# A change to a kernel

A Trainium2 kernel in Tile. Each change is traced through the code before it is run; then its result is given, and at the end why.

## The inputs

From the reference program:

~~~python
kernel_name = 'mk_flamingo_gated_d2_seqx_r4_4506b8'
~~~

The reference program's inputs, by name, type and shape:

~~~text
x: float32 [8, 512, 256]
ctx_512: float32 [8, 512, 128]
g_xattn: float32 [2]
g_ffn: float32 [2]
L0_xattn_Wk: float32 [256, 256]
L0_xattn_bk: float32 [256]
L0_xattn_Wq: float32 [256, 256]
L0_xattn_bq: float32 [256]
L0_xattn_Wv: float32 [256, 256]
L0_xattn_bv: float32 [256]
L0_xattn_Wck: float32 [128, 256]
L0_xattn_bck: float32 [256]
L0_xattn_Wcq: float32 [256, 256]
L0_xattn_bcq: float32 [256]
L0_xattn_Wcv: float32 [128, 256]
L0_xattn_bcv: float32 [256]
L0_xattn_Wp: float32 [256, 256]
L0_xattn_bp: float32 [256]
L0_ffn_W1: float32 [1024, 256]
L0_ffn_b1: float32 [1024]
L0_ffn_W2: float32 [256, 1024]
L0_ffn_b2: float32 [256]
L1_xattn_ln1_g: float32 [256]
L1_xattn_ln1_b: float32 [256]
L1_xattn_ln2_g: float32 [256]
L1_xattn_ln2_b: float32 [256]
L1_xattn_a1_wq: float32 [16, 256, 32]
L1_xattn_a1_wk: float32 [16, 256, 32]
L1_xattn_a1_wv: float32 [16, 256, 32]
L1_xattn_a1_li1_w: float32 [512, 256]
L1_xattn_a1_li1_b: float32 [256]
L1_xattn_a1_lnx_g: float32 [256]
L1_xattn_a1_lnx_b: float32 [256]
L1_xattn_a1_lny_g: float32 [256]
L1_xattn_a1_lny_b: float32 [256]
L1_xattn_a1_ln3_g: float32 [256]
L1_xattn_a1_ln3_b: float32 [256]
L1_xattn_a1_li2_w: float32 [256, 1024]
L1_xattn_a1_li2_b: float32 [1024]
L1_xattn_a1_li3_w: float32 [1024, 256]
L1_xattn_a1_li3_b: float32 [256]
L1_xattn_a2_wq: float32 [16, 256, 32]
L1_xattn_a2_wk: float32 [16, 128, 32]
L1_xattn_a2_wv: float32 [16, 128, 32]
L1_xattn_a2_li1_w: float32 [512, 256]
L1_xattn_a2_li1_b: float32 [256]
L1_xattn_a2_lnx_g: float32 [256]
L1_xattn_a2_lnx_b: float32 [256]
L1_xattn_a2_lny_g: float32 [128]
L1_xattn_a2_lny_b: float32 [128]
L1_xattn_a2_ln3_g: float32 [256]
L1_xattn_a2_ln3_b: float32 [256]
L1_xattn_a2_li2_w: float32 [256, 1024]
L1_xattn_a2_li2_b: float32 [1024]
L1_xattn_a2_li3_w: float32 [1024, 256]
L1_xattn_a2_li3_b: float32 [256]
L1_ffn_w1: float32 [1024, 256]
L1_ffn_conv_w: float32 [1024, 1, 3]
L1_ffn_conv_b: float32 [1024]
L1_ffn_w2: float32 [256, 1024]
~~~

## The kernel

This version passes the check below. Parts that the changes do not touch are left out, as marked.

~~~python
from contextlib import ExitStack
import concourse.bass as bass
import concourse.tile as tile
from concourse import mybir, bass_isa
from concourse.masks import make_identity
from concourse._compat import with_exitstack
F32 = mybir.dt.float32
BF16 = mybir.dt.bfloat16
AF = mybir.ActivationFunctionType
ALU = mybir.AluOpType
AX = mybir.AxisListType
PSUM = bass.MemoryType.PSUM
P = 128
B, T, C, CC = 8, 512, 256, 128
H = 16
NT = T // P
NB = B * NT
FF = 1024
NF = FF // P
# ... lines 20 to 25 stand in the diff
    ("a1_ln3_g", 2), ("a1_ln3_b", 2), ("a1_li2_b", 8),
    ("a2_lnx_g", 2), ("a2_lnx_b", 2), ("a2_lny_g", 1), ("a2_lny_b", 1),
    ("a2_ln3_g", 2), ("a2_ln3_b", 2), ("a2_li2_b", 8),
    ("conv_w", 24), ("conv_b", 8),
]
_ROWS_0 = ["bv", "bcv", "bp", "b2"]
_ROWS_1 = ["ln1_g", "ln1_b", "ln2_g", "ln2_b", "a1_li1_b", "a1_li3_b", "a2_li1_b", "a2_li3_b"]
_W_0 = [("wck", 512), ("wk", 1024), ("wcv", 256), ("wv", 512), ("wq", 1024), ("wcq", 1024), ("wp", 512)]
_W_A1 = [("wv", 1024), ("wq", 1024), ("wk", 1024), ("li1", 1024), ("li2", 2048), ("li3", 2048)]
_W_A2 = [("wk", 512), ("wv", 512), ("wq", 1024), ("li1", 1024), ("li2", 2048), ("li3", 2048)]
def _places(spec):
    at, out = 0, {}
    for name, n in spec:
        out[name] = (at, at + n)
        at += n
    return out, at
# ... lines 42 to 53 stand in the diff
        nc.scalar.dma_start(self.cols, ins["cols"])
        self.gate = keep.tile([P, 4], F32, name="gate")
        nc.scalar.dma_start(self.gate, ins["gates"].partition_broadcast(P))
        nc.scalar.activation(self.gate, self.gate, AF.Tanh)
        self.rows0 = keep.tile([P, len(_ROWS_0), C], F32, name="rows0")
        nc.scalar.dma_start(self.rows0, ins["rows0"].partition_broadcast(P))
        self.ident = keep.tile([P, P], F32, name="ident")
        make_identity(nc, self.ident)
        self.cmask = keep.tile([P, P], F32, name="cmask")
        nc.gpsimd.memset(self.cmask, 0.0)
        nc.gpsimd.affine_select(
            out=self.cmask, in_=self.cmask, compare_op=ALU.is_ge, fill=NEG,
            base=0, pattern=[[-1, P]], channel_multiplier=1,
        )
        self.mhalf = keep.tile([P, NT], F32, name="mhalf")
        nc.vector.memset(self.mhalf, -0.5)
        self.magic = keep.tile([P, 1], F32, name="magic")
        nc.vector.memset(self.magic, MAGIC)
# ... lines 72 to 77 stand in the diff
    def col(self, name, i=0):
        a = self.col_at[name][0] + i
        return self.cols[:, a : a + 1]
    def row0(self, name):
        return self.rows0[:, _ROWS_0.index(name), :]
    def bank(self):
        return self.m1.tile([P, T], F32, tag="m1", name="ps1")
    def ln_stats(self, x, mv, rstd):
        nc = self.nc
        n = x.shape[1]
        st = self.small.tile([P, NT, 6], F32, tag="bnst", name="bnst")
        ve = self.small.tile([P, NT], F32, tag="ve", name="ve")
        for i in range(n):
            nc.vector.bn_stats(st[:, i, :], x[:, i, :])
            nc.vector.bn_aggr(mv[:, i, :], st[:, i, :])
        nc.gpsimd.tensor_scalar(ve[:, :n], mv[:, :, 1], EPS, None, ALU.add)
        nc.gpsimd.tensor_tensor(rstd, ve[:, :n], self.mhalf[:, :n], ALU.pow)
    def ln(self, x, out):
        mv = self.small.tile([P, NT, 2], F32, tag="mv", name="mv")
        rstd = self.small.tile([P, NT], F32, tag="rstd", name="rstd")
        self.ln_stats(x, mv, rstd)
        self.normalize(x, out, mv, rstd)
    def normalize(self, x, out, mv, rstd):
        for i in range(x.shape[1]):
            self.nc.vector.tensor_scalar(
                out[:, i, :], x[:, i, :], mv[:, i, 0:1], rstd[:, i : i + 1],
                ALU.subtract, ALU.mult,
            )
    def transposed(self, z, evacuate):
        for c in range(z.shape[2] // P):
            ps = self.bank()
# ... lines 109 to 112 left out
            evacuate(c, ps)
    def project(self, w, xT, lo, n):
        ps = self.bank()
        nch = xT.shape[1]
        for c in range(nch):
            self.nc.tensor.matmul(
                ps[:n, :], w[:, c, lo : lo + n], xT[:, c, :], start=(c == 0), stop=(c == nch - 1)
            )
        return ps
    def attend(self, QT, KT, V, D, mode):
        nc, small = self.nc, self.small
        causal, strict = mode == "causal", mode == "strict"
        ov = self.bank()[:, : NT * 4 * D].rearrange("p (q j d) -> p q j d", q=NT, j=4)
        sums = small.tile([P, NT, 4], F32, tag="sums", name="sums")
        nmax = small.tile([P, NT, 4], F32, tag="nmax", name="nmax")
        for qt in range(NT):
            nk = (qt + 1) * P if causal else T
            blocks = range(qt + 1) if causal else range(qt, NT) if strict else range(NT)
            diag = slice(qt * P, (qt + 1) * P)
            for jp in range(2):
                ps = self.st.tile([P, 2, T], F32, tag="st", name="ps_s")
# ... lines 134 to 147 left out
                for jj in range(2):
                    j = 2 * jp + jj
                    nc.scalar.activation(
                        pe[:, jj, :nk], ps[:, jj, :nk], AF.Exp,
                        bias=nmax[:, qt, j : j + 1], accum_out=sums[:, qt, j : j + 1],
                    )
                if strict:
                    nc.gpsimd.affine_select(
                        out=pe[:, :, diag], in_=pe[:, :, diag], compare_op=ALU.is_gt, fill=0.0,
                        base=0, pattern=[[0, 2], [1, P]], channel_multiplier=-1,
                    )
                for jj in range(2):
# ... lines 160 to 165 left out
                    pt = self.work.tile([P, T], F32, tag="pt", name="pt", bufs=4)
# ... lines 167 to 179 left out
    def layer0_xattn(self, w8pool):
        nc, tc, ins = self.nc, self.tc, self.ins
        with (
            tc.tile_pool(name="w0", bufs=1) as wpool,
            tc.tile_pool(name="stage0", bufs=2) as stage,
# ... lines 185 to 208 left out
                xnT = work.tile([P, 2, T], F32, tag="xnT", name="xnT")
# ... lines 210 to 229 left out
                        QT = work.tile([P, T], F32, tag="QT", name="QT", bufs=4)
                        KT = work.tile([P, T], F32, tag="KT", name="KT", bufs=4)
# ... lines 232 to 272 left out
        nc, small = self.nc, self.small
# ... lines 274 to 280 left out
        sc, rs, lo, hi = one("sc"), one("rs"), one("lo"), one("hi")
# ... lines 282 to 293 left out
        nc, small = self.nc, self.small
        n = src.shape[1]
        w = stage.tile([P, n], F32, tag="wst", name=f"{name}_f")
# ... lines 297 to 310 left out
        nc.scalar.activation(w, w, AF.Identity, scale=rs, bias=self.magic)
# ... lines 312 to 314 left out
    def layer0_ffn(self):
        nc, tc, ins, small = self.nc, self.tc, self.ins, self.small
        with tc.tile_pool(name="w1", bufs=1) as wpool, tc.tile_pool(name="work1", bufs=2) as work:
# ... lines 318 to 327 left out
            with tc.tile_pool(name="hbuf", bufs=1) as hbuf:
                hT = hbuf.tile([P, B, NF, T], F32, name="hT")
# ... lines 330 to 380 left out
    def heads(self, pre, w, xnT, ynT, vt, mode):
        nc, work = self.nc, self.work
        o = work.tile([P, NT, 2 * C], F32, tag="o", name="o", bufs=1)
        for g in range(4):
            QT = work.tile([P, T], F32, tag="QT", name="QT", bufs=2)
            KT = work.tile([P, T], F32, tag="KT", name="KT", bufs=2)
            nc.scalar.mul(QT, self.project(w["wq"], xnT, g * P, P), 32.0 ** -0.5)
            nc.vector.tensor_copy(KT, self.project(w["wk"], ynT, g * P, P))
            ov, rec = self.attend(
                QT, KT, lambda kt, j: vt[:, kt, (4 * g + j) * 32 : (4 * g + j + 1) * 32], 32, mode
            )
            nc.vector.tensor_tensor(
                o[:, :, g * P : (g + 1) * P].rearrange("p q (j d) -> p q j d", j=4),
                ov, rec, ALU.mult,
            )
        oT = work.tile([P, 4, T], F32, tag="hT", name="oT", bufs=1)
        self.transposed(o, lambda c, ps: nc.scalar.copy(oT[:, c, :], ps))
        return oT
    def new_recs(self, pool):
        pass
    def close_recs(self, layer):
        pass
    def block(self, pre, w, xres, yT_src, mode, out):
        nc, work = self.nc, self.work
        z = work.tile([P, NT, C], F32, tag="z", name="z", bufs=1)
        self.ln(xres, z)
        xnT = work.tile([P, 2, T], F32, tag="xnT", name="xnT", bufs=1)
        ynT = yT_src
        if ynT is None:
            ynT = work.tile([P, 2, T], F32, tag="ynT", name="ynT", bufs=1)
        def evacuate(c, ps):
            nc.scalar.activation(
                xnT[:, c, :], ps, AF.Identity,
                scale=self.col(f"{pre}_lnx_g", c), bias=self.col(f"{pre}_lnx_b", c),
            )
            if yT_src is None:
                nc.vector.tensor_scalar(
                    ynT[:, c, :], ps, self.col(f"{pre}_lny_g", c), self.col(f"{pre}_lny_b", c),
                    ALU.mult, ALU.add,
                )
        self.transposed(z, evacuate)
        nch = ynT.shape[1]
        vt = work.tile([P, NT, 2 * C], F32, tag="vt", name="vt", bufs=1)
        for kt in range(NT):
# ... lines 425 to 431 left out
        oT = self.heads(pre, w, xnT, ynT, vt, mode)
        xo = work.tile([P, NT, C], F32, tag="xo", name="xo", bufs=1)
        b1, b3 = self.row1v(f"{pre}_li1_b"), self.row1v(f"{pre}_li3_b")
        for qt in range(NT):
# ... lines 436 to 443 left out
        z3 = work.tile([P, NT, C], F32, tag="z", name="z3", bufs=1)
        self.ln(xo, z3)
        x3T = work.tile([P, 2, T], F32, tag="xnT", name="x3T", bufs=1)
# ... lines 447 to 453 left out
        hT = work.tile([P, NF, T], F32, tag="hT", name="hT", bufs=1)
# ... lines 455 to 457 left out
        for qt in range(NT):
# ... lines 459 to 466 left out
    def row1v(self, name):
        return self.rows1[:, _ROWS_1.index(name), :]
# ... lines 469 to 471 left out
        shape = [P, NT, C]
# ... lines 473 to 477 left out
        nc, tc, ins = self.nc, self.tc, self.ins
        with tc.tile_pool(name="w2", bufs=1) as wpool, tc.tile_pool(name="work2", bufs=1) as work:
# ... lines 480 to 492 left out
            self.rows1 = wpool.tile([P, len(_ROWS_1), C], F32, name="rows1")
# ... lines 494 to 496 left out
                ctx = work.tile([P, NT, CC], F32, tag="ctx", name="ctx", bufs=1)
# ... lines 498 to 523 left out
        nc, small = self.nc, self.small
        n = src.shape[1]
        w = stage.tile([P, n], F32, tag="wst", name=f"{name}_f")
        nc.sync.dma_start(w, src)
        m = small.tile([P, 1], F32, tag="wm", name="wm")
        nc.vector.tensor_reduce(m, w, AX.X, ALU.add, apply_absolute_value=True)
# ... lines 530 to 544 left out
        ps = self.bank()
# ... lines 546 to 551 left out
    def layer1_ffn(self):
        nc, tc, ins, small = self.nc, self.tc, self.ins, self.small
        with tc.tile_pool(name="wt", bufs=1) as wpool, tc.tile_pool(name="work3", bufs=2) as work:
            with tc.tile_pool(name="stage3", bufs=2) as stage:
                w1, u1 = self.weights_ternary(wpool, stage, ins["f1_w1"], "t1")
                w2, u2 = self.weights_ternary(wpool, stage, ins["f1_w2"], "t2")
            w1 = w1.rearrange("p (c f) -> p c f", c=2)
            w2 = w2.rearrange("p (f c) -> p f c", f=NF)
# ... lines 560 to 564 left out
            for b in range(B):
                xb = self.x[:, b * NT : (b + 1) * NT, :]
# ... lines 567 to 587 left out
                for f in range(NF):
                    hp = hps[(b * NF + f) % len(hps)]
                    ps = self.project(w1, xq, f * P, P)
                    nc.vector.tensor_tensor(hp[:, 1 : T + 1], ps, ur, ALU.mult)
                    a = work.tile([P, T], F32, tag="a", name="a")
                    nc.scalar.activation(
                        a, hp[:, 0:T], AF.Identity,
                        scale=self.col("conv_w", 3 * f), bias=self.col("conv_b", f),
                    )
                    for k in (1, 2):
                        nc.vector.scalar_tensor_tensor(
                            a, hp[:, k : k + T], self.col("conv_w", 3 * f + k), a,
                            ALU.mult, ALU.add,
# ... lines 601 to 606 left out
                ps = self.bank()
# ... lines 608 to 611 left out
                m = small.tile([P, NT], F32, tag="am", name="am2")
                sc = small.tile([P, NT], F32, tag="asc", name="asc2")
                un = small.tile([P, NT], F32, tag="aun", name="aun2")
# ... lines 615 to 617 left out
                nc.scalar.copy(sr, self.as_row(sc))
                nc.vector.tensor_tensor(
                    h, h, sr.unsqueeze(1).to_broadcast([P, NF, T]), ALU.mult
                )
                hq = work.tile([P, NF, T], BF16, tag="hq", name="hq")
                nc.vector.tensor_scalar(hq, h, MAGIC, MAGIC, ALU.add, ALU.subtract)
                k = small.tile([P, NT], F32, tag="ak", name="ak")
                nc.vector.tensor_scalar(k, un, u2, self.gate[:, 3:4], ALU.mult, ALU.mult)
                for i in range(NT):
                    ps = self.bank()
                    for f in range(NF):
                        nc.tensor.matmul(
                            ps[:, :C], hq[:, f, i * P : (i + 1) * P], w2[:, f, :],
                            start=(f == 0), stop=(f == NF - 1),
                        )
                    o = work.tile([P, C], F32, tag="o", name="o", bufs=3)
                    nc.vector.scalar_tensor_tensor(
                        o, ps[:, :C], k[:, i : i + 1], xb[:, i, :], ALU.mult, ALU.add
# ... lines 636 to 648 stand in the diff
        self.recs = pool.tile([P, B * 8, 16], F32, name="recs")
        self.n_recs = 0
    def next_rec(self):
        r = self.recs[:, self.n_recs, :]
        self.n_recs += 1
        return r
    def close_recs(self, layer):
        nc, e = self.nc, self.ext[:, 2 * layer : 2 * layer + 2]
        assert self.n_recs == B * 8
        nc.vector.tensor_reduce(e[:, 0:1], self.recs, AX.XY, ALU.max)
        nc.vector.tensor_reduce(e[:, 1:2], self.recs, AX.XY, ALU.min, negate=True)
    def flag(self, pool):
        nc = self.nc
        a = pool.tile([P, 4], F32, name="fl_a")
        nc.gpsimd.partition_all_reduce(a, self.ext, P, bass_isa.ReduceOp.max)
        m = pool.tile([P, 2], F32, name="fl_m")
        nc.vector.tensor_tensor(m, a[:, 0:2], a[:, 2:4], ALU.max)
        bad = pool.tile([P, 2], F32, name="fl_b")
        nc.vector.tensor_scalar(bad[:, 0:1], m[:, 0:1], 1e30, None, ALU.is_gt)
# ... lines 668 to 723 stand in the diff
                inst.ins, self.last_pe.ins.name,
                mybir.DependencyInfo(mybir.DependencyClass.NoSync, mybir.DependencyReason.DATA),
                reason="woven order",
            )
        self.last_pe = inst
    def mm(self, out, lhsT, rhs, start=True, stop=True):
        self.pe(self.nc.tensor.matmul(out, lhsT, rhs, start=start, stop=stop, skip_group_check=True))
    def tp(self, out, in_):
        self.pe(self.nc.tensor.transpose(out, in_, self.ident))
    def proj(self, w, xT, lo):
        ps = self.bank()
        nch = xT.shape[1]
# ... lines 736 to 754 stand in the diff
            tc.tile_pool(name="w0", bufs=1) as wpool,
            tc.tile_pool(name="work0", bufs=2) as work,
            tc.tile_pool(name="stage0", bufs=1) as stage,
            tc.tile_pool(name="st0", bufs=3, space=PSUM) as self.st,
            tc.tile_pool(name="ov0", bufs=1, space=PSUM) as self.ovp,
            tc.tile_pool(name="m0", bufs=1, space=PSUM) as self.m1,
        ):
            self.work, self.stage, self.w8pool = work, stage, w8pool
            self.new_recs(wpool)
            self.load0(wpool)
            self.pending = self.last_pe = None
            self.seqs = {}
            self.norm0(0)
            for _ in self.pre0(0):
                pass
            for _ in self.pairs0(0, 0):
                pass
# ... lines 772 to 778 stand in the diff
    def dense0_a(self, b):
        if b + 1 < B:
            self.norm0(b + 1)
        yield from self.pairs0(b, 1)
        if b:
            yield from self.post0(b - 1)
        if b == 1:
            self.w8 = {
                n: self.weights8(self.w8pool, self.stage, self.ins[f"f0_{n}"], n)
                for n in ("w1", "w2")
            }
    def dense0_b(self, b):
        if b + 1 < B:
            yield from self.pre0(b + 1)
            yield from self.pairs0(b + 1, 0)
    def load0(self, wpool):
        nc, ins = self.nc, self.ins
        at, n = _places(_W_0)
        for b in range(1, B):
            nc.gpsimd.dma_start(
                self.x[:, b * NT : (b + 1) * NT, :], ins["x"][b].rearrange("(t p) c -> p t c", p=P)
            )
        self.wqk = {}
        for name in ("wck", "wcq", "wk", "wq"):
            a, e = at[name]
            nch = (e - a) // 512
            raw = self.stage.tile([P, nch, 2, 2, 4, 32], F32, tag="raw", name=f"{name}_raw", bufs=2)
            nc.sync.dma_start(raw.rearrange("p c u e j d -> p (c u e j d)"), ins["w0"][:, a:e])
            w = wpool.tile([P, nch, 2, 4, 2, 16], F32, name=f"{name}_p")
            for c in range(nch):
# ... lines 809 to 812 left out
        for name, nch in (("wcv", 1), ("wv", 2)):
            a, e = at[name]
            w = wpool.tile([P, nch, C], F32, name=f"{name}_t")
            nc.sync.dma_start(w.rearrange("p c f -> p (c f)"), ins["w0"][:, a:e])
            self.wv0[name] = w
        self.qkb = wpool.tile([P, 4, 2], F32, name="qkb")
        a = self.col_at["bq"][0]
        src = ins["cols"][:, a : a + 16].rearrange("p (k u e) -> p k u e", k=4, u=2)
# ... lines 821 to 831 left out
        pt = wpool.tile([P, 32], F32, name="par_t")
# ... lines 833 to 850 left out
        self.vts = [
            [wpool.tile([P, NT, H, 32], F32, name=f"v{s}_{i}") for i in range(2)] for s in range(2)
# ... lines 853 to 855 left out
    def norm0(self, b):
        nc, work = self.nc, self.work
        xb = self.x[:, b * NT : (b + 1) * NT, :]
# ... lines 859 to 865 left out
        self.seqs[b] = dict(ctxT=ctxT, z=z)
    def pre0(self, b):
        nc, work = self.nc, self.work
        q = self.seqs[b]
        ctxT, z = q["ctxT"], q["z"]
        xnT = q["xnT"] = work.tile([P, 2, T], F32, tag="xnT", name="xnT")
        def values(s, src, w, bias):
            vt = self.vts[s][b % 2]
            nch = src.shape[1]
            for k2 in range(NT // 2):
                ps = self.bank()
                for k in range(2):
                    kt = 2 * k2 + k
# ... lines 879 to 898 left out
    def pairs0(self, b, u):
        nc, work = self.nc, self.work
        q = self.seqs[b]
        for s in range(2):
            src = (q["xnT"], q["ctxT"])[s]
            ps = self.proj(self.wqk[("wq", "wcq")[s]], q["xnT"], u * P)
            QT = work.tile([P, T], F32, tag="QT", name="QT", bufs=4)
# ... lines 906 to 910 left out
            KT = [work.tile([P, T], F32, tag="KT", name="KT", bufs=8) for _ in range(2)]
# ... lines 912 to 918 left out
    def steps0(self, b, u):
        nc, work = self.nc, self.work
        q = self.seqs[b]
        st = {}
        def front(e, s, kt):
            QT, KT = q[u, s]
            lo = kt * P if s == 0 else 0
            pss = [self.st.tile([P, 2, T], F32, tag="st", name="ps_s") for _ in range(2)]
            for j in (2, 3, 0, 1):
                r = slice(32 * j, 32 * j + 32)
                self.mm(pss[j // 2][:, j % 2, lo:], KT[e][r, kt * P : (kt + 1) * P], QT[r, lo:])
            pt = work.tile([P, 4, T], F32, tag="pt", name="pt", bufs=3)
            for jp in range(2):
                nc.scalar.activation(pt[:, 2 * jp : 2 * jp + 2, lo:], pss[jp][:, :, lo:], AF.Exp)
            if s == 0:
                diag = pt[:, :, kt * P : (kt + 1) * P]
                nc.gpsimd.affine_select(
                    out=diag, in_=diag, compare_op=ALU.is_ge, fill=0.0,
                    base=0, pattern=[[0, 4], [1, P]], channel_multiplier=-1,
                )
            return lambda: back(e, s, kt, lo, pt)
        def back(e, s, kt, lo, pt):
            g = 2 * u + e
            if kt == 0:
                st["ov"] = self.ovp.tile([P, T], F32, tag="ov", name="ov")
            ov = st["ov"]
            vt = self.vts[s][b % 2]
            for j in (2, 3, 0, 1):
                self.mm(
                    ov[32 * j : 32 * j + 32, lo:], vt[:, kt, 4 * g + j, :], pt[:, j, lo:],
                    kt == 0, kt == NT - 1,
                )
            if kt < NT - 1:
                return
            ot = work.tile([P, 16, 32], F32, tag="ot", name="ot", bufs=2)
            nc.vector.transpose(ot.rearrange("p b d -> p (b d)"), ov)
            rec = self.next_rec()
            nc.vector.reciprocal(rec, ot[:, :, 16])
            recb = rec.unsqueeze(2).to_broadcast([P, 16, 16])
            if e == 0 and s == 0:
                st["yn"] = work.tile([P, 16, 32], F32, tag="yn", name="yn", bufs=2)
            yn = st["yn"][:, :, 16 * e : 16 * e + 16]
            if s == 0:
                nc.vector.tensor_tensor(yn, ot[:, :, 0:16], recb, ALU.mult)
            else:
                yc = work.tile([P, 16, 16], F32, tag="yc", name="yc", bufs=2)
                nc.vector.tensor_tensor(yc, ot[:, :, 0:16], recb, ALU.mult)
                nc.vector.tensor_tensor(yn, yn, yc, ALU.add)
                if e == 1:
                    yT = work.tile([P, T], F32, tag="yT", name="yT", bufs=4)
                    nc.vector.transpose(yT, st["yn"].rearrange("p b d -> p (b d)"))
                    q["yT", u] = yT
        return [
            lambda e=e, s=s, kt=kt: front(e, s, kt)
            for e in range(2) for s in range(2) for kt in range(NT)
        ]
    def post0(self, b):
        nc = self.nc
        q = self.seqs.pop(b)
        xb = self.x[:, b * NT : (b + 1) * NT, :]
        for q2 in range(NT // 2):
            ps = self.bank()
            for k in range(2):
                qt = 2 * q2 + k
                for u in range(2):
                    self.mm(
                        ps[:, k * C : (k + 1) * C], q["yT", u][:, qt * P : (qt + 1) * P],
                        self.wp[:, u, :], u == 0, u == 1,
                    )
            x2 = xb[:, 2 * q2 : 2 * q2 + 2, :]
            nc.vector.scalar_tensor_tensor(
                x2, ps.rearrange("p (k c) -> p k c", k=2), self.gate[:, 0:1], x2, ALU.mult, ALU.add
            )
            yield 1.7
        sl = slice(b * NT, (b + 1) * NT)
        self.ln_stats(xb, self.mv1[:, sl, :], self.rstd1[:, sl])
        for k, op in ((0, ALU.max), (1, ALU.min)):
            e = self.ext1[:, k, sl]
            nc.vector.tensor_reduce(e, xb, AX.X, op)
            nc.vector.tensor_tensor(e, e, self.mv1[:, sl, 0], ALU.subtract)
            nc.vector.tensor_tensor(e, e, self.rstd1[:, sl], ALU.mult)
# ... lines 1000 to 1037 stand in the diff
    if isinstance(k, Fast):
        k.flag(ctx.enter_context(tc.tile_pool(name="flags", bufs=1)))
    k.layer1_ffn()
@with_exitstack
def flamingo_kernel(ctx: ExitStack, tc: tile.TileContext, ins, out):
    nc = tc.nc
    pool = ctx.enter_context(tc.tile_pool(name="flag", bufs=1))
    fast = Fast(tc, ins, out)
    fast.flag_i = pool.tile([1, 1], mybir.dt.int32, name="flag_i")
    run(tc, fast)
    bad = nc.values_load(fast.flag_i[0:1, 0:1])
    with tc.If(bad > 0):
        run(tc, General(tc, ins, out))
def _pack(v):
# ... lines 1052 to 1054 left out
    def chunks(w):
        n = w.shape[0] // P
        return w.reshape(n, P, -1).transpose(1, 0, 2).reshape(P, -1)
    def heads32(w):
        out = np.zeros((*w.shape[:-1], H, 32), f32)
        out[..., :16] = w.reshape(*w.shape[:-1], H, 16)
        return out.reshape(*w.shape[:-1], H * 32)
# ... lines 1062 to 1067 left out
    cols = {
# ... lines 1069 to 1072 left out
    for pre in ("a1", "a2"):
        for n in ("lnx_g", "lnx_b", "lny_g", "lny_b", "ln3_g", "ln3_b", "li2_b"):
            cols[f"{pre}_{n}"] = l1(f"{pre}_{n}")
    packed = []
    for name, n in _COLS:
        if name == "conv_w":
            c = a["L1_ffn_conv_w"].reshape(NF, P, 3).transpose(1, 0, 2).reshape(P, 3 * NF)
        else:
            c = colsof(cols[name])
        assert c.shape == (P, n), (name, c.shape)
# ... lines 1083 to 1110 left out
def kernel(**inputs):
# ... lines 1112 to 1117 left out
    arrays, ins = {}, {}
    for name, a in _pack(inputs).items():
        a = _np.ascontiguousarray(a)
        arrays[f"in_{name}_dram"] = a
        ins[name] = nc.dram_tensor(
# ... lines 1123 to 1129 left out
~~~

## The check

Each version is built for the chip and then run in the instruction-level simulator with its race detector on. The run must end, and the outputs must be finite and agree with the reference within bounds. A version can fail by a data race, a semaphore race, a deadlock, NaN or inf, wrong values, a read of memory that it has not written, or a refusal by the build. The simulator fills memory that was never written with NaN and refuses most reads of bytes that still belong to an earlier tile. Tile gives a tile its slot at its first write; tiles of one tag take their slots in the order in which the code first writes them, while other ready work may be reordered; a deadlock over slots is found when the kernel is built. The race detector takes semaphore waits and drains, with what follows from them, as order. Queue order serves between TensorE's matmuls and transposes, except in the row-tile case below; on another engine it does not order a compute instruction's write after an earlier compute instruction's read, whatever the distance. It also counts as data races, when nothing orders them, two engines on one PSUM bank and 32-partition quadrant, reads included; two matmuls from different row tiles of one tiling mode into one bank and quadrant; and two Pool instructions in which different Q7 cores both read or both write the same 16 partitions, the cores being counted from each operand's start partition. A wait on an engine's compute instruction covers its earlier compute instructions. Most reads of SBUF or PSUM bytes last written under another tensor's name are refused, padding included.

## Change 1, to the kernel above

~~~diff
--- before.py
+++ after.py
@@ -20,6 +20,7 @@
 EPS = 1e-5
 MAGIC = 12582912.0
 NEG = -1.0e30
+WAIT = 4.0
 _COLS = [
     ("bq", 4), ("bk", 4), ("bcq", 4), ("bck", 4), ("b1", 8),
     ("a1_lnx_g", 2), ("a1_lnx_b", 2), ("a1_lny_g", 2), ("a1_lny_b", 2),
@@ -42,12 +43,12 @@
 class General:
     def __init__(self, tc, ins, out):
         self.tc, self.nc, self.ins, self.out = tc, tc.nc, ins, out
-    def setup(self, ctx):
+    def setup(self, ctx, ctx0):
         nc, tc, ins = self.nc, self.tc, self.ins
         keep = ctx.enter_context(tc.tile_pool(name="keep", bufs=1))
         self.small = ctx.enter_context(tc.tile_pool(name="small", bufs=3))
         self.open_psum(ctx)
-        self.x = keep.tile([P, NB, C], F32, name="x")
+        self.x = self.home_of_x(keep, ctx, ctx0).tile([P, NB, C], F32, name="x")
         nc.sync.dma_start(self.x[:, 0:NT, :], ins["x"][0].rearrange("(t p) c -> p t c", p=P))
         self.col_at, ncol = _places(_COLS)
         self.cols = keep.tile([P, ncol], F32, name="cols")
@@ -72,6 +73,8 @@
         self.mv1 = keep.tile([P, NB, 2], F32, name="mv1")
         self.rstd1 = keep.tile([P, NB], F32, name="rstd1")
         self.ext1 = keep.tile([P, 2, NB], F32, name="ext1")
+    def home_of_x(self, keep, ctx, ctx0):
+        return keep
     def open_psum(self, ctx):
         self.st = ctx.enter_context(self.tc.tile_pool(name="st", bufs=2, space=PSUM))
         self.m1 = ctx.enter_context(self.tc.tile_pool(name="m1", bufs=4, space=PSUM))
@@ -636,13 +639,19 @@
                     )
                     nc.sync.dma_start(self.out[b, i * P : (i + 1) * P, :], o)
 class Fast(General):
-    def setup(self, ctx):
-        super().setup(ctx)
+    def setup(self, ctx, ctx0):
+        super().setup(ctx, ctx0)
         nc, tc = self.nc, self.tc
-        keep = ctx.enter_context(tc.tile_pool(name="keep2", bufs=1))
+        keep = self.keep2
+        dram = ctx.enter_context(tc.tile_pool(name="dram", bufs=1, space=bass.MemoryType.DRAM))
+        self.xd = [dram.tile([P, NT, C], F32, name=f"xd{b}") for b in range(B)]
+        self.xd2 = [dram.tile([P, NT, C], F32, name=f"xd2_{b}") for b in range(B)]
         self.ones = keep.tile([P, 32], F32, name="ones")
         nc.vector.memset(self.ones, 1.0)
         self.ext = keep.tile([P, 4], F32, name="ext")
+    def home_of_x(self, keep, ctx, ctx0):
+        self.keep2 = ctx.enter_context(self.tc.tile_pool(name="keep2", bufs=1))
+        return ctx0.enter_context(self.tc.tile_pool(name="x", bufs=1))
     def open_psum(self, ctx):
         pass
     def new_recs(self, pool):
@@ -668,56 +677,6 @@
         nc.vector.tensor_scalar(bad[:, 1:2], m[:, 1:2], -1e-30, None, ALU.is_gt)
         nc.vector.tensor_tensor(bad[:, 0:1], bad[:, 0:1], bad[:, 1:2], ALU.max)
         nc.vector.tensor_copy(self.flag_i, bad[0:1, 0:1])
-    def attend(self, QT, KT, V, mode, sums_apart):
-        nc, work = self.nc, self.work
-        causal, strict = mode == "causal", mode == "strict"
-        ov = self.bank()
-        sm = self.bank() if sums_apart else None
-        order = list(reversed(range(NT))) if strict else list(range(NT))
-        for n, kt in enumerate(order):
-            lo = kt * P if causal else 0
-            diag = slice(kt * P, (kt + 1) * P)
-            pt = work.tile([P, 4, T], F32, tag="pt", name="pt", bufs=3)
-            pss = []
-            for jp in range(2):
-                ps = self.st.tile([P, 2, T], F32, tag="st", name="ps_s")
-                pss.append(ps)
-                for jj in range(2):
-                    r = slice(32 * (2 * jp + jj), 32 * (2 * jp + jj) + 32)
-                    nc.tensor.matmul(ps[:, jj, lo:], KT[r, diag], QT[r, lo:], start=True, stop=True)
-            for jp in range(2):
-                nc.scalar.activation(pt[:, 2 * jp : 2 * jp + 2, lo:], pss[jp][:, :, lo:], AF.Exp)
-            if causal:
-                nc.gpsimd.affine_select(
-                    out=pt[:, :, diag], in_=pt[:, :, diag], compare_op=ALU.is_ge, fill=0.0,
-                    base=0, pattern=[[0, 4], [1, P]], channel_multiplier=-1,
-                )
-                parts = [(lambda j: pt[:, j, lo:], slice(lo, T))]
-            elif strict:
-                dg = work.tile([P, 4, P], F32, tag="dg", name="dg", bufs=2)
-                nc.gpsimd.affine_select(
-                    out=dg, in_=pt[:, :, diag], compare_op=ALU.is_gt, fill=0.0,
-                    base=0, pattern=[[0, 4], [-1, P]], channel_multiplier=1,
-                )
-                parts = [(lambda j: dg[:, j, :], diag)]
-                if kt:
-                    parts.insert(0, (lambda j: pt[:, j, : kt * P], slice(0, kt * P)))
-            else:
-                parts = [(lambda j: pt[:, j, :], slice(0, T))]
-            if sums_apart:
-                for j in range(4):
-                    nc.tensor.matmul(
-                        sm[32 * j : 32 * j + 32, :], self.ones, pt[:, j, :],
-                        start=(n == 0), stop=(n == NT - 1), skip_group_check=True,
-                    )
-            for i, (rhs, cols) in enumerate(parts):
-                for j in range(4):
-                    nc.tensor.matmul(
-                        ov[32 * j : 32 * j + 32, cols], V(kt, j), rhs(j),
-                        start=(n == 0 and i == 0),
-                        stop=(n == NT - 1 and i == len(parts) - 1), skip_group_check=True,
-                    )
-        return ov, sm
     def pe(self, inst):
         if self.last_pe is not None:
             self.tc.add_manual_dep(
@@ -736,19 +695,24 @@
         for c in range(nch):
             self.mm(ps, w[:, c, lo : lo + P], xT[:, c, :], c == 0, c == nch - 1)
         return ps
-    def weave(self, fronts, dense, total):
+    def weave(self, fronts, dense, total, rest_first=False):
         done = 0.0
         for i, front in enumerate(fronts):
             back = front()
+            if rest_first and self.pending is not None:
+                self.flush()
             for cost in dense:
-                done += cost
-                if done >= total * (i + 1) / (len(fronts) - 2):
+                done += WAIT if cost is None else cost
+                if cost is None or done >= total * (i + 1) / (len(fronts) - 2):
                     break
             if self.pending is not None:
-                self.pending()
+                self.flush()
             self.pending = back
         for _ in dense:
             pass
+    def flush(self):
+        self.pending()
+        self.pending = None
     def layer0_xattn(self, w8pool):
         nc, tc = self.nc, self.tc
         with (
@@ -772,7 +736,7 @@
             for b in range(B):
                 self.weave(self.steps0(b, 0), self.dense0_a(b), 15.0)
                 self.weave(self.steps0(b, 1), self.dense0_b(b), 19.0)
-            self.pending()
+            self.flush()
             for _ in self.post0(B - 1):
                 pass
             self.close_recs(0)
@@ -1000,38 +964,346 @@
     def layer0_ffn(self):
         with self.tc.tile_pool(name="m1f", bufs=8, space=PSUM) as self.m1:
             super().layer0_ffn()
+        for b in range(B):
+            self.nc.sync.dma_start(
+                self.xd[b].rearrange("p t c -> p (t c)"),
+                self.x[:, b * NT : (b + 1) * NT, :].rearrange("p t c -> p (t c)"),
+            )
     def layer1_xattn(self):
+        nc, tc = self.nc, self.tc
         with (
-            self.tc.tile_pool(name="st1", bufs=2, space=PSUM) as self.st,
-            self.tc.tile_pool(name="m1a", bufs=4, space=PSUM) as self.m1,
+            tc.tile_pool(name="w2", bufs=1) as wpool,
+            tc.tile_pool(name="wst", bufs=1) as self.wst,
+            tc.tile_pool(name="work2", bufs=1) as work,
+            tc.tile_pool(name="st1", bufs=2, space=PSUM) as self.st,
+            tc.tile_pool(name="ac1", bufs=1, space=PSUM) as self.ovp,
+            tc.tile_pool(name="m1a", bufs=2, space=PSUM) as self.m1,
         ):
-            super().layer1_xattn()
-    def layer1_ffn(self):
-        with self.tc.tile_pool(name="m1g", bufs=8, space=PSUM) as self.m1:
-            super().layer1_ffn()
-    def heads(self, pre, w, xnT, ynT, vt, mode):
-        nc, work = self.nc, self.work
-        oT = work.tile([P, 4, T], F32, tag="hT", name="oT", bufs=1)
-        for g in range(4):
-            QT = work.tile([P, T], F32, tag="QT", name="QT", bufs=2)
-            KT = work.tile([P, T], F32, tag="KT", name="KT", bufs=2)
-            nc.scalar.mul(QT, self.project(w["wq"], xnT, g * P, P), 32.0 ** -0.5)
-            nc.vector.tensor_copy(KT, self.project(w["wk"], ynT, g * P, P))
-            ov, sm = self.attend(
-                QT, KT, lambda kt, j: vt[:, kt, (4 * g + j) * 32 : (4 * g + j + 1) * 32], mode, True
+            self.work = work
+            self.new_recs(wpool)
+            self.last_pe = self.pending = None
+            self.seqs = {b: {} for b in range(B)}
+            self.load1(wpool)
+            for _ in self.pre1(0):
+                pass
+            for p in range(B // 2):
+                b, c = 2 * p, 2 * p + 1
+                if p:
+                    self.slot1(b, 0, self.both(self.mlp1(c - 2, 1), self.pre1(c)), 82.0)
+                else:
+                    self.slot1(b, 0, self.pre1(c), 22.0)
+                self.slot1(c, 0, self.mlp1(b, 0), 72.0)
+                self.slot1(b, 1, self.mlp1(c, 0), 72.0)
+                if c + 1 < B:
+                    self.slot1(c, 1, self.both(self.mlp1(b, 1), self.pre1(c + 1)), 82.0)
+                else:
+                    self.slot1(c, 1, self.mlp1(b, 1), 54.0)
+            self.flush()
+            for _ in self.mlp1(B - 1, 1):
+                pass
+            self.close_recs(1)
+    def slot1(self, b, blk, dense, total):
+        self.weave(self.steps1(b, blk), dense, total, rest_first=True)
+    def both(self, one, two):
+        live = [[one, 0], [two, 0]]
+        while live:
+            for s in list(live):
+                if s[1] and len(live) > 1:
+                    s[1] -= 1
+                    continue
+                try:
+                    cost = next(s[0])
+                except StopIteration:
+                    live.remove(s)
+                    continue
+                if cost is None and len(live) > 1:
+                    s[1] = 2
+                else:
+                    yield cost
+    def load1(self, wpool):
+        nc, ins = self.nc, self.ins
+        self.rows1 = wpool.tile([P, len(_ROWS_1), C], F32, name="rows1")
+        nc.scalar.dma_start(self.rows1, ins["rows1"].partition_broadcast(P))
+        self.w1s = []
+        for pre, spec, nchy in (("a1", _W_A1, 2), ("a2", _W_A2, 1)):
+            at, _ = _places(spec)
+            w = {}
+            for name, nch, ln in (("wq", 2, "lnx"), ("wk", nchy, "lny"), ("wv", nchy, "lny")):
+                a, e = at[name]
+                t = w[name] = wpool.tile([P, nch, 2 * C], F32, name=f"{pre}_{name}")
+                nc.sync.dma_start(t.rearrange("p c f -> p (c f)"), ins[f"w_{pre}"][:, a:e])
+                ps = self.bank()
+                if name == "wv":
+                    for c in range(nch):
+                        self.mm(
+                            ps, self.col(f"{pre}_{ln}_b", c).to_broadcast([P, P]), t[:, c, :],
+                            c == 0, c == nch - 1,
+                        )
+                    bias = wpool.tile([P, 2 * C], F32, name=f"{pre}_{name}_b")
+                    nc.vector.tensor_copy(bias, ps)
+                else:
+                    for g in range(4):
+                        for c in range(nch):
+                            self.mm(
+                                ps[:, g : g + 1], t[:, c, g * P : (g + 1) * P],
+                                self.col(f"{pre}_{ln}_b", c), c == 0, c == nch - 1,
+                            )
+                    bias = wpool.tile([P, 4], F32, name=f"{pre}_{name}_b")
+                    s = 32.0 ** -0.5 if name == "wq" else 1.0
+                    nc.vector.tensor_scalar(bias, ps[:, 0:4], s, None, ALU.mult)
+                w[name + "_b"] = bias
+                for c in range(nch):
+                    nc.vector.tensor_scalar(
+                        t[:, c, :], t[:, c, :], self.col(f"{pre}_{ln}_g", c), None, ALU.mult
+                    )
+            self.w1s.append(w)
+        self.wl = {}
+        for name in ("li1", "li2", "li3"):
+            self.next_weight(name, 0)
+    def next_weight(self, name, blk):
+        spec, pre = ((_W_A1, "a1"), (_W_A2, "a2"))[blk]
+        a, e = _places(spec)[0][name]
+        nch = {"li1": 4, "li2": 2, "li3": NF}[name]
+        t = self.wst.tile([P, nch, (e - a) // nch], F32, tag=name, name=name)
+        self.nc.sync.dma_start(t.rearrange("p c f -> p (c f)"), self.ins[f"w_{pre}"][:, a:e])
+        self.wl[name] = t
+    def after(self, name, b, blk):
+        if (b, blk) == (B - 1, 1):
+            return
+        nxt = (1 - blk if b % 2 else blk)
+        self.next_weight(name, nxt)
+    def transpose1(self, z, evacuate):
+        for c in range(z.shape[2] // P):
+            ps = self.bank()
+            for i in range(NT):
+                self.tp(ps[:, i * P : (i + 1) * P], z[:, i, c * P : (c + 1) * P])
+            evacuate(c, ps)
+            yield 0.9
+    def values1(self, b, blk, src):
+        nc = self.nc
+        w = self.w1s[blk]
+        vt = self.seqs[b]["vt"] = self.work.tile([P, NT, 2 * C], F32, tag="vt", name="vt", bufs=2)
+        nch = src.shape[1]
+        for kt in range(NT):
+            ps = self.bank()
+            for c in range(nch):
+                self.mm(ps, src[:, c, kt * P : (kt + 1) * P], w["wv"][:, c, :], c == 0, c == nch - 1)
+            nc.vector.tensor_tensor(vt[:, kt, :], ps, w["wv_b"], ALU.add)
+            yield 1.0 * nch
+    def pair1(self, b, blk, g):
+        nc, work, q, w = self.nc, self.work, self.seqs[b], self.w1s[blk]
+        ps = self.proj(w["wq"], q["zT"], g * P)
+        QT = work.tile([P, T], F32, tag="QT", name="QT", bufs=2)
+        nc.scalar.activation(
+            QT, ps, AF.Identity, scale=32.0 ** -0.5, bias=w["wq_b"][:, g : g + 1]
+        )
+        yield 2.0
+        src = q["cT"] if blk else q["zT"]
+        ps = self.proj(w["wk"], src, g * P)
+        KT = work.tile([P, T], F32, tag="KT", name="KT", bufs=2)
+        nc.vector.tensor_scalar(KT, ps, w["wk_b"][:, g : g + 1], None, ALU.add)
+        q["QK", g] = (QT, KT)
+        yield 1.0 * src.shape[1]
+    def pre1(self, b):
+        nc, work, q, small = self.nc, self.work, self.seqs[b], self.small
+        xb = work.tile([P, NT, C], F32, tag="xb", name="xb", bufs=2)
+        nc.sync.dma_start(
+            xb.rearrange("p t c -> p (t c)"), self.xd[b].rearrange("p t c -> p (t c)")
+        )
+        mv = small.tile([P, NT, 2], F32, tag="mv", name="mv")
+        rstd = small.tile([P, NT], F32, tag="rstd", name="rstd")
+        st = small.tile([P, NT, 6], F32, tag="bnst", name="bnst")
+        for i in range(NT):
+            nc.vector.bn_stats(st[:, i, :], xb[:, i, :])
+            nc.vector.bn_aggr(mv[:, i, :], st[:, i, :])
+        nc.gpsimd.tensor_scalar(rstd, mv[:, :, 1], 1.0 + EPS, EPS * EPS, ALU.mult, ALU.add)
+        nc.gpsimd.tensor_tensor(rstd, rstd, self.mhalf, ALU.pow)
+        res3 = q["res3"] = work.tile([P, NT, C], F32, tag="res3", name="res3", bufs=3)
+        self.normalize(xb, res3, mv, rstd)
+        yield from self.enter1(b, 0, "ln1", "a1")
+        yield from self.values1(b, 0, q["zT"])
+        yield from self.pair1(b, 0, 0)
+    def enter1(self, b, blk, ln, pre):
+        nc, work, q = self.nc, self.work, self.seqs[b]
+        res3 = q["res3"]
+        shape = [P, NT, C]
+        def row(name):
+            return self.row1v(name).unsqueeze(1).to_broadcast(shape)
+        nc.vector.tensor_tensor(res3, res3, row(f"{ln}_g"), ALU.mult)
+        nc.gpsimd.tensor_tensor(res3, res3, row(f"{ln}_b"), ALU.add)
+        z = work.tile(shape, F32, tag="z", name="z", bufs=2)
+        self.ln(res3, z)
+        res1 = q["res1"] = work.tile(shape, F32, tag="res1", name="res1", bufs=2)
+        nc.gpsimd.tensor_tensor(res1, res3, row(f"{pre}_li1_b"), ALU.add)
+        nc.gpsimd.tensor_tensor(res3, res3, row(f"{pre}_li3_b"), ALU.add)
+        yield None
+        yield None
+        zT = q["zT"] = work.tile([P, 2, T], F32, tag="zT", name="zT", bufs=2)
+        yield from self.transpose1(z, lambda c, ps: nc.scalar.copy(zT[:, c, :], ps))
+    def keys1(self, b):
+        nc, work, q = self.nc, self.work, self.seqs[b]
+        ctx = work.tile([P, NT, CC], F32, tag="ctx", name="ctx")
+        nc.gpsimd.dma_start(ctx, self.ins["ctx"][b].rearrange("(t p) c -> p t c", p=P))
+        self.ln(ctx, ctx)
+        yield None
+        cT = q["cT"] = work.tile([P, 1, T], F32, tag="cT", name="cT", bufs=2)
+        yield from self.transpose1(ctx, lambda c, ps: nc.scalar.copy(cT[:, c, :], ps))
+        yield from self.values1(b, 1, cT)
+    def mlp1(self, b, blk):
+        nc, work, q = self.nc, self.work, self.seqs[b]
+        pre = ("a1", "a2")[blk]
+        res1, res3 = q["res1"], q["res3"]
+        li1, li2, li3 = (self.wl[n] for n in ("li1", "li2", "li3"))
+        xo = work.tile([P, NT, C], F32, tag="xo", name="xo")
+        yield None
+        for q2 in range(NT // 2):
+            ps = self.bank()
+            for k in range(2):
+                qt = 2 * q2 + k
+                for g in range(4):
+                    self.mm(
+                        ps[:, k * C : (k + 1) * C], q["oT", g][:, qt * P : (qt + 1) * P],
+                        li1[:, g, :], g == 0, g == 3,
+                    )
+                if k:
+                    s = slice(2 * q2, 2 * q2 + 2)
+                    nc.vector.tensor_tensor(
+                        xo[:, s, :], ps.rearrange("p (k c) -> p k c", k=2), res1[:, s, :], ALU.add
+                    )
+                yield 2.0
+        self.after("li1", b, blk)
+        z = work.tile([P, NT, C], F32, tag="z", name="z3", bufs=2)
+        self.ln(xo, z)
+        nc.gpsimd.tensor_tensor(res3, res3, xo, ALU.add)
+        if blk:
+            xb = work.tile([P, NT, C], F32, tag="xb", name="xr", bufs=2)
+            nc.sync.dma_start(
+                xb.rearrange("p t c -> p (t c)"), self.xd[b].rearrange("p t c -> p (t c)")
             )
+            nc.vector.scalar_tensor_tensor(
+                res3, res3, self.gate[:, 1:2], xb, ALU.mult, ALU.add
+            )
+            yield None
+        else:
+            yield from self.keys1(b)
+        x3T = work.tile([P, 2, T], F32, tag="x3T", name="x3T")
+        yield from self.transpose1(
+            z,
+            lambda c, ps: nc.scalar.activation(
+                x3T[:, c, :], ps, AF.Identity,
+                scale=self.col(f"{pre}_ln3_g", c), bias=self.col(f"{pre}_ln3_b", c),
+            ),
+        )
+        hT = work.tile([P, NF, T], F32, tag="hT", name="hT")
+        for f in range(NF):
+            ps = self.proj(li2, x3T, f * P)
+            nc.scalar.activation(hT[:, f, :], ps, AF.Identity, bias=self.col(f"{pre}_li2_b", f))
+            yield 2.0
+        self.after("li2", b, blk)
+        nc.scalar.activation(hT, hT, AF.Gelu)
+        yield None
+        for q2 in range(NT // 2):
+            ps = self.bank()
+            for k in range(2):
+                qt = 2 * q2 + k
+                for f in range(NF):
+                    self.mm(
+                        ps[:, k * C : (k + 1) * C], hT[:, f, qt * P : (qt + 1) * P], li3[:, f, :],
+                        f == 0, f == NF - 1,
+                    )
+                if k:
+                    p2 = ps.rearrange("p (k c) -> p k c", k=2)
+                    r = res3[:, 2 * q2 : 2 * q2 + 2, :]
+                    if blk:
+                        nc.vector.scalar_tensor_tensor(
+                            r, p2, self.gate[:, 1:2], r, ALU.mult, ALU.add
+                        )
+                    else:
+                        nc.vector.tensor_tensor(r, p2, r, ALU.add)
+                yield 4.0
+        self.after("li3", b, blk)
+        if blk:
+            nc.sync.dma_start(
+                self.xd2[b].rearrange("p t c -> p (t c)"), res3.rearrange("p t c -> p (t c)")
+            )
+            del self.seqs[b]
+            return
+        self.ln(res3, res3)
+        yield from self.enter1(b, 1, "ln2", "a2")
+        yield from self.pair1(b, 1, 0)
+    def steps1(self, b, blk):
+        nc, work, q = self.nc, self.work, self.seqs[b]
+        strict = blk == 0
+        order = list(reversed(range(NT))) if strict else list(range(NT))
+        st = {}
+        def front(g, n):
+            kt = order[n]
+            if n == 0:
+                st["next"] = self.pair1(b, blk, g + 1) if g < 3 else iter(())
+            QT, KT = q["QK", g]
+            diag = slice(kt * P, (kt + 1) * P)
+            pss = [self.st.tile([P, 2, T], F32, tag="st", name="ps_s") for _ in range(2)]
+            for j in (2, 3, 0, 1):
+                r = slice(32 * j, 32 * j + 32)
+                self.mm(pss[j // 2][:, j % 2, :], KT[r, diag], QT[r, :])
+            pt = work.tile([P, 4, T], F32, tag="pt", name="pt", bufs=2)
+            for jp in range(2):
+                nc.scalar.activation(pt[:, 2 * jp : 2 * jp + 2, :], pss[jp], AF.Exp)
+            parts = [(pt, slice(0, T))]
+            if strict:
+                dg = work.tile([P, 4, P], F32, tag="dg", name="dg", bufs=2)
+                nc.gpsimd.affine_select(
+                    out=dg, in_=pt[:, :, diag], compare_op=ALU.is_gt, fill=0.0,
+                    base=0, pattern=[[0, 4], [-1, P]], channel_multiplier=1,
+                )
+                parts = [(pt, slice(0, kt * P))] if kt else []
+                parts.append((dg, diag))
+            if n in (1, 2):
+                next(st["next"], None)
+            return lambda: back(g, n, kt, pt, parts)
+        def back(g, n, kt, pt, parts):
+            if n == 0:
+                st["sm"] = self.ovp.tile([P, T], F32, tag="sm", name="sm")
+                st["ov"] = self.ovp.tile([P, T], F32, tag="ov", name="ov")
+            sm, ov = st["sm"], st["ov"]
+            for j in (2, 3, 0, 1):
+                self.mm(sm[32 * j : 32 * j + 32, :], self.ones, pt[:, j, :], n == 0, n == NT - 1)
+            for i, (p, cols) in enumerate(parts):
+                for j in (2, 3, 0, 1):
+                    h = 4 * g + j
+                    self.mm(
+                        ov[32 * j : 32 * j + 32, cols], q["vt"][:, kt, 32 * h : 32 * h + 32],
+                        p[:, j, : cols.stop - cols.start],
+                        n == 0 and i == 0, n == NT - 1 and i == len(parts) - 1,
+                    )
+            if n < NT - 1:
+                return
             rec = self.next_rec()
             rt = work.tile([P, 16, 32], F32, tag="rt", name="rt", bufs=1)
             nc.vector.transpose(rt.rearrange("p b d -> p (b d)"), sm)
             nc.vector.reciprocal(rec, rt[:, :, 0])
             rb = work.tile([P, T], F32, tag="rb", name="rb", bufs=2)
             nc.vector.transpose(rb, rec.unsqueeze(2).to_broadcast([P, 16, 32]))
-            nc.vector.tensor_tensor(oT[:, g, :], ov, rb, ALU.mult)
-        return oT
+            oT = q["oT", g] = work.tile([P, T], F32, tag="oT", name="oT", bufs=8)
+            nc.vector.tensor_tensor(oT, ov, rb, ALU.mult)
+        return [lambda g=g, n=n: front(g, n) for g in range(4) for n in range(NT)]
+    def layer1_ffn(self):
+        with (
+            self.tc.tile_pool(name="m1g", bufs=8, space=PSUM) as self.m1,
+            self.tc.tile_pool(name="xf", bufs=1) as pool,
+        ):
+            self.x = pool.tile([P, NB, C], F32, name="xf")
+            for b in range(B):
+                self.nc.gpsimd.dma_start(
+                    self.x[:, b * NT : (b + 1) * NT, :].rearrange("p t c -> p (t c)"),
+                    self.xd2[b].rearrange("p t c -> p (t c)"),
+                )
+            super().layer1_ffn()
 @with_exitstack
 def run(ctx: ExitStack, tc: tile.TileContext, k):
-    k.setup(ctx)
-    with tc.tile_pool(name="w8", bufs=1) as w8pool:
+    with ExitStack() as ctx0:
+        k.setup(ctx, ctx0)
+        w8pool = ctx0.enter_context(tc.tile_pool(name="w8", bufs=1))
         k.layer0_xattn(w8pool)
         k.layer0_ffn()
     k.layer1_xattn()
~~~

### Trace

1. Hunks in order.
- `WAIT = 4.0`: a pacing constant.
- `setup(ctx, ctx0)`, `home_of_x`: `Fast` puts `x` in its own SBUF pool on `ctx0`. `General` keeps it in `keep`.
- `Fast.setup`: DRAM tiles `xd`, `xd2`, eight each. `keep2` opens before `x`.
- `Fast.attend` and `Fast.heads` are removed.
- `weave`: `rest_first`, `None` costs, `flush`.
- `layer0_xattn` calls `flush`. `layer0_ffn` stores `x` to `xd`.
- `layer1_xattn` is new: PSUM pools `st1` (2 slots of 2 banks), `ac1` (`sm`, `ov`), `m1a` (2 banks). Its SBUF pools are `w2`, `wst`, `work2`, with `QT` and `KT` at `bufs=2`.
- `layer1_ffn` reloads a new `x` from `xd2`. `run` holds `ctx0`.

2. Pools. SBUF opens as keep, small, keep2, x, w8. `ctx0` closes w8, then x, which is stack order. The `dram` pool is in another memory. `General` keeps `x` in `keep`, and its `ctx0` holds only w8. `_W_0` and layer 0 never called the removed `attend`, because `steps0` does that work. Closed.

3. PSUM in layer 1: `st` 2 × 2 banks, `sm` 1, `ov` 1, `m1` 2, which makes 8 of 8 banks. It fits with nothing spare.

4. SBUF in layer 1.
- `work2`, in KiB: xb 8, res3 12, z 8, res1 8, zT 8, ctx 2, cT 4, xo 4, x3T 4, hT 16, QT 4, KT 4, pt 16, dg 4, rt 2, rb 4, oT 16, vt 16. The sum is 140 = 143360 bytes.
- `w2`: weights 20480, biases 4224, rows1 8192, recs 4096, together 36992. `wst`: 20480.
- `keep` is about 6240 (cols 94 floats, rows0 4096, two 512-byte tiles, small ones). `small` and `keep2` are about 2000.
- The total is near 209100. The Trainium skill gives about 208 KiB usable (212992 bytes), so this fits by under 4 KiB, with some small tags unseen.

5. Who writes the new reads? `xd[b]` is stored in `layer0_ffn` before `pre1` loads it. `xd2[b]` is stored at the end of `mlp1(b, 1)` before `layer1_ffn` loads it. Tile tracks both DRAM tiles. `q["oT", 3]` is written by the last `back` of a slot, and `rest_first` flushes that before `dense` starts `mlp1`. Record count: 8 sequences × 2 blocks × 4 groups = 64 = `B * 8`. Closed.

6. The `vt` and `zT` rings (2). In order: (0,0), (1,0), (0,1) made in slot (1,0), (1,1) made in slot (0,1), (2,0) made in slot (1,1). Each new one replaces a tile whose slot of steps has ended. Closed.

7. The `QT` ring (2) is harder. In a slot, `if n in (1, 2): next(st["next"], None)` writes QT of group g+1 at n=1 and KT at n=2. The dense generator also writes QT and KT of the next slot's group 0. Do two buffers always suffice?

8. Slot (0,0), dense `pre1(1)`, total 22. Every i pulls at least one item. Items are None, None, 0.9, 0.9, 2, 2, 2, 2, then Q, K. `done` stays above 22(i+1)/14, so one item goes per step, and Q is emitted at i=8, K at i=9. QT order is then g2 (i=5), next0 (i=8), g3 (i=9). QT g3 waits for g2, which is read up to front i=11. Meanwhile the projection banks of Q g3 and K g3 hold both `m1` slots. The generator is exhausted at i=10 and front i=11 needs only `st`, so PE reaches it and everything releases. No cycle here. Exps may pass the waiting QT activation, since other ready work may be reordered.

9. Slots with `mlp1(b, 0)`, total 72. Costs before Q are 4+8+4+0.9+4+1.8+16+4+16+8+1.8 = 68.5, while the i=12 threshold is 66.9. Q therefore comes at i=13 or so, after front i=11. It replaces g2, whose readers are all issued. Closed.

10. Slot (1,1), dense `both(mlp1(0,1), pre1(2))`, total 82, threshold 5.857(i+1). `both` swallows a `None` while two are live and skips two rounds. `done` goes:
- i=0: 2, 4, 6.
- i=1: 8, 8.9, 9.8, 11.8.
- i=2: 13.8, 14.7, 16.7, 17.6.
- i=3: 19.6, 21.6 (first li2), 23.6 (Q of (2,0), group 0).
- i=4: 25.6, 27.6 (its K), 29.6 (third li2).

The next slot's QT is thus written at i=3, in place of g0, whose four fronts are issued. It stays live until slot (2,0), so it occupies one of the two QT slots for the rest of this slot. KT is the same from i=4.

11. Continue.
- i=5 is front(1,1), and after it `pair1` projects Q of g2 into a bank X. Its activation must write a new QT. The slots hold g1 and next0. g1 is read by fronts i=4..7, so X stays held until the front of i=7 has run on TensorE. Dense at i=5 does li2 items 4, 5, 6 (31.6, 33.6, 35.6) through bank Y, each evacuated by an ACT write to `hT`.
- i=6 is front(1,2), and `pair1` projects K of g2 into Y. `KT` has g1 and next0 live, so Y is held until front i=7 as well.
- Then dense at i=6 (threshold 41, done 35.6) runs `ps = self.proj(li2, x3T, f * P)` for item 7. That needs a third `m1` bank.

12. Can front i=7 overtake that projection? `pe` puts a manual dependency from each TensorE instruction to `self.last_pe`, reason "woven order", and both `proj` and `front` go through `self.mm`. The S matmuls of i=7 are therefore behind li2 item 7. Item 7 waits for X or Y. X waits for the QT activation, which waits for the release of QT g1, which waits for the i=7 matmuls. Y waits for KT g1 in the same way. The cycle is closed. Reordering on ACT or VectorE does not break it, because the missing release is on TensorE.

13. Would a slightly different count avoid it? Next0 is written at i=3 and item 7 falls at i=6. Li2 and li3 projections remain through the middle steps, so a shift by one item leaves both rings and both banks in the same state. The cycle does not depend on timing.

14. Remaining places. `dg` and `pt` go on Pool and are SBUF only. `transpose` reads `sm` from PSUM and writes `rt` in SBUF. `rec`, `rb` and `oT` each read one PSUM tensor at most. The `sm` and `ov` matmuls in one bank cover disjoint quadrants as in layer 0. Nothing there is met before the slot cycle, which appears when Tile schedules the build.

15. Weighing: the only certain fault is the QT/KT and `m1` slot cycle in `slot1(1, 1, ...)`. The thin SBUF margin is the second risk. The forecast is a deadlock found at build.

Verdict before the run: it deadlocks (chance of passing: 7 in 100).

### Result

The version deadlocked.

~~~text
DeadlockException: Deadlock detected!
Tile ctx_9997 (needed by I-9998, InstDMACopy from kernel.py::1146) is waiting for a slot of tag 'ctx' (without tag= or offset=, a tile's tag is its name) of pool 'work2' (bufs=1); all of that tag's slots are held by ctx_9360.
Tile li2_8375 (needed by I-8376, InstDMACopy from kernel.py::1068) is waiting for a slot of tag 'li2' (without tag= or offset=, a tile's tag is its name) of pool 'wst' (bufs=1); all of that tag's slots are held by li2_7776.
Tile li3_8500 (needed by I-8501, InstDMACopy from kernel.py::1068) is waiting for a slot of tag 'li3' (without tag= or offset=, a tile's tag is its name) of pool 'wst' (bufs=1); all of that tag's slots are held by li3_7901.
Tile li1_8725 (needed by I-8726, InstDMACopy from kernel.py::1068) is waiting for a slot of tag 'li1' (without tag= or offset=, a tile's tag is its name) of pool 'wst' (bufs=1); all of that tag's slots are held by li1_8164.
Tile xb_10479 (needed by I-10480, InstDMACopy from kernel.py::1110) is waiting for a slot of tag 'xb' (without tag= or offset=, a tile's tag is its name) of pool 'work2' (bufs=2); all of that tag's slots are held by xb_8624, xr_8747.
Tile res3_8639 (needed by I-8640, InstTensorScalarPtr from kernel.py::105) is waiting for a slot of tag 'res3' (without tag= or offset=, a tile's tag is its name) of pool 'work2' (bufs=3); all of that tag's slots are held by res3_6267, res3_6362, res3_8084.
Tile QT_8322 (needed by I-8323, InstActivation from kernel.py::1097) is waiting for a slot of tag 'QT' (without tag= or offset=, a tile's tag is its name) of pool 'work2' (bufs=2); all of that tag's slots are held by QT_8140, QT_8271.
Tile KT_8357 (needed by I-8358, InstTensorScalarPtr from kernel.py::1104) is waiting for a slot of tag 'KT' (without tag= or offset=, a tile's tag is its name) of pool 'work2' (bufs=2); all of that tag's slots are held by KT_8211, KT_8304.
[cut]
~~~

## Trying a fix

Steps 11 and 12 found it. `QT_8322` waits while `QT_8140` (group 1) and `QT_8271` (the next slot's group 0) hold both slots; `KT_8357` waits likewise on `KT_8211` and `KT_8304`. A third slot each is needed. `oT` can give up the space, because its ring exceeds its need.

~~~diff
--- before.py
+++ after.py
@@ -1094,5 +1094,5 @@
         nc, work, q, w = self.nc, self.work, self.seqs[b], self.w1s[blk]
         ps = self.proj(w["wq"], q["zT"], g * P)
-        QT = work.tile([P, T], F32, tag="QT", name="QT", bufs=2)
+        QT = work.tile([P, T], F32, tag="QT", name="QT", bufs=3)
         nc.scalar.activation(
             QT, ps, AF.Identity, scale=32.0 ** -0.5, bias=w["wq_b"][:, g : g + 1]
@@ -1101,5 +1101,5 @@
         src = q["cT"] if blk else q["zT"]
         ps = self.proj(w["wk"], src, g * P)
-        KT = work.tile([P, T], F32, tag="KT", name="KT", bufs=2)
+        KT = work.tile([P, T], F32, tag="KT", name="KT", bufs=3)
         nc.vector.tensor_scalar(KT, ps, w["wk_b"][:, g : g + 1], None, ALU.add)
         q["QK", g] = (QT, KT)
@@ -1285,5 +1285,5 @@
             rb = work.tile([P, T], F32, tag="rb", name="rb", bufs=2)
             nc.vector.transpose(rb, rec.unsqueeze(2).to_broadcast([P, 16, 32]))
-            oT = q["oT", g] = work.tile([P, T], F32, tag="oT", name="oT", bufs=8)
+            oT = q["oT", g] = work.tile([P, T], F32, tag="oT", name="oT", bufs=6)
             nc.vector.tensor_tensor(oT, ov, rb, ALU.mult)
         return [lambda g=g, n=n: front(g, n) for g in range(4) for n in range(NT)]
~~~

At most groups g, g+1 and the next slot's group 0 are live, so three slots suffice and both `m1` banks drain. Two more 2 KiB tiles are paid for by two fewer `oT` tiles, leaving `work2` at 140 KiB. The four old `oT` tiles are read by i=1, and the first new one is written at i=4. Passing is likelier than not; a hidden second fault or the thin SBUF margin remains the risk. Chance of passing: 74 in 100.

The patched version passed the check.

The run confirms that three `QT` and `KT` slots end the deadlock; the patched version was not run on a chip. The patch cures the fault for the check and gives up two spare `oT` slots; that hunk was not tested alone. "read by i=1" fails in `slot1(7, 1, ...)`: at 54.0 two `li1` items come at i=2, still before i=4. By the same count, projecting the next slot's group 0 after the weave in `slot1` would also mend it, without the prefetch; that was not run.

## Why change 1 failed

The deciding rule comes from the code: a projection waiting to be evacuated holds its bank, and `pe` puts every later matmul behind the next projection, which needs a bank, including the matmuls that would free the evacuation's slot. Before the change, `heads` made `QT` and `KT` of a group just before its `attend`, prefetched nothing for another sequence, and had four `m1a` banks and no woven order.

On a chip. The build stops while the instructions are being ordered, so no program exists and nothing reaches a chip.

The trace in hindsight. The forecast was right. Steps 10 to 12 decided it, and their recount holds: at `5.857(i+1)` the dense stream emits Q of group 0 at i=3 and its K at i=4, and `li2` item 7 comes at i=6.

Step 15 is too narrow: "the only certain fault is" the cycle in `slot1(1, 1, ...)`. `slot1(2, 0, ...)` and the later slots with 82.0 interleave the same two generators, so the two-slot rings would meet the same cycle there; those slots were not run alone.

The patched version leaves `work2` at 140 KiB and was built, so the thin margin of step 15 was not a fault.

To carry over. When a change interleaves two generators that share a tag ring and a small PSUM pool under a forced TensorE order, count the live tiles per tag at each step, prefetched ones included. Check that, while projections waiting to be evacuated hold every bank, nothing that needs another bank comes in the TensorE order before the matmul that would release their slots. Holding every bank is not enough by itself: in step 8 both are held, and nothing before front i=11 needs one.
